# A change to a kernel

A Trainium2 kernel in Tile for eight cores. Each change is traced through the code before it is run; then its result is given, and at the end why.

## The inputs

From the reference program:

~~~python
kernel_name = 'mk_decoder_postln_d1_seqx_r8_e80d7c'
~~~

The reference program's inputs, by name, type and shape, before any split over the cores:

~~~text
x: bfloat16 [8, 256, 128]
ctx_1024: bfloat16 [8, 256, 128]
L0_attn_ln_scale: bfloat16 [128]
L0_attn_ln_bias: bfloat16 [128]
L0_attn_qkv_kernel: bfloat16 [128, 3, 1024]
L0_attn_out_kernel: bfloat16 [1024, 128]
L0_xattn_Wq: bfloat16 [128, 128]
L0_xattn_Wk: bfloat16 [128, 128]
L0_xattn_Wv: bfloat16 [128, 128]
L0_xattn_gru_wih: bfloat16 [384, 128]
L0_xattn_gru_whh: bfloat16 [384, 128]
L0_xattn_gru_bih: bfloat16 [384]
L0_xattn_gru_bhh: bfloat16 [384]
L0_xattn_slot_norm_w: bfloat16 [128]
L0_xattn_input_norm_w: bfloat16 [128]
L0_ffn_w_g: bfloat16 [128, 8]
L0_ffn_c_fc: bfloat16 [8, 128, 512]
L0_ffn_c_proj: bfloat16 [8, 512, 128]
~~~

## The kernel

This version passes the check below.

~~~python
from contextlib import ExitStack
import ml_dtypes
import numpy as np
from concourse import bass, mybir
from concourse.replica_groups import get_cc_xor_peer_info
BF = mybir.dt.bfloat16
F32 = mybir.dt.float32
FR = mybir.dt.float32r
U32 = mybir.dt.uint32
A = mybir.AluOpType
ACT = mybir.ActivationFunctionType
X = mybir.AxisListType.X
SH = ("core_a", "core_b", "hbm")
def input_shard_spec():
    return {"x": (None, SH, None), "ctx_1024": (SH, None, None)}
def _consts():
    q = np.arange(128)
    grp = (q % 32) // 8
    s = q % 8
    k = np.arange(32)
    ml = np.zeros((128, 128), np.float32)
    mr = np.zeros((128, 32), np.float32)
    for b in range(4):
        ml[b] = grp == b
        mr[b] = np.where(k // 8 == b, 0.0, -1e10)
    for a in range(8):
        ml[4 + a] = s == a
        mr[4 + a] = np.where(k % 8 <= a, 0.0, -1e10)
    mr = np.tile(np.repeat(mr, 8, axis=1), (1, 2))
    strict = (q[:, None] < q[None, :]).astype(np.float32)
    incl = (q[:, None] <= q[None, :]).astype(np.float32)
    brow = np.zeros((128, 128), np.float32)
    brow[:2] = 1.0
    e = np.zeros((128, 2), np.float32)
    e[0] = np.float32(ml_dtypes.bfloat16(1e-6))
    e[1] = np.float32(1e-6) - e[0]
    return np.concatenate([np.eye(128, dtype=np.float32), ml, mr, strict, incl, brow, e], axis=1).astype(ml_dtypes.bfloat16)
def kernel(tc, ins, outs):
    nc = tc.nc
    out = outs[0]
    V, S, G, T = nc.vector, nc.scalar, nc.gpsimd, nc.tensor
    i = {k.replace("L0_", ""): v for k, v in ins.items()}
    ctab = nc.inline_tensor(_consts(), name="ctab")
    with tc.sbuf_pool(name="w", bufs=1) as wp, ExitStack() as es:
        pools = ExitStack()
        es.enter_context(pools)
        pp = pools.enter_context(tc.psum_pool(name="ps", bufs=4))
        pd = pools.enter_context(tc.psum_pool(name="pd", bufs=2))
        def sb(shape, dt, name):
            return wp.tile(shape, dt, name=name)
        def ps(name, dt=F32):
            return pp.tile([128, 512 if dt == F32 else 1024], dt, name=name, tag="ps")
        def ps2(name):
            return pd.tile([128, 2, 512], F32, name=name, tag="pd")
        sched = tc.manual_schedule(engines={mybir.EngineType.PE, mybir.EngineType.Activation, mybir.EngineType.DVE, mybir.EngineType.Pool})
        sched.__enter__()
        xs = sb([128, 2, 128], BF, "xs")
        nc.sync.dma_start(out=xs[:], in_=i["x"].rearrange("s (p t) d -> (s p) t d", t=2))
        cb = sb([128, 1154], BF, "cb")
        S.dma_start(out=cb[:], in_=ctab[:, :])
        idn, mL, mR = cb[:, 0:128], cb[:, 128:256], cb[:, 256:768]
        strict, incl, brow, epsr = cb[:, 768:896], cb[:, 896:1024], cb[:, 1024:1152], cb[:, 1152:1154]
        lnr = [sb([2, 128], BF, f"lnr{n}") for n in range(2)]
        lnv = sb([128, 4], F32, "lnv")
        def lnload(n):
            nm = ["attn_ln_scale", "attn_ln_bias", "xattn_slot_norm_w", "xattn_input_norm_w"][n]
            G.dma_start(out=lnr[n // 2][n % 2:n % 2 + 1, :], in_=i[nm].rearrange("(o p) -> o p", o=1))
        def lncols(n):
            p = pp.tile([128, 1024], BF, name=f"plnv{n}", tag="ps")
            T.transpose(p[:, 0:2], lnr[n][:], cb[0:2, 0:2])
            V.tensor_copy(lnv[:, 2 * n:2 * n + 2], p[:, 0:2])
        lnload(0)
        lnload(1)
        wqkv = sb([128, 3, 1024], BF, "wqkv")
        for n, e in enumerate([nc.sync, S, nc.sync]):
            e.dma_start(out=wqkv[:, n], in_=i["attn_qkv_kernel"][:, n])
        ctx = sb([128, 2, 128], BF, "ctx")
        S.dma_start(out=ctx[:], in_=i["ctx_1024"].rearrange("o (p t) d -> (o p) t d", t=2))
        wo = sb([128, 8, 128], BF, "wo")
        nc.sync.dma_start(out=wo[:], in_=i["attn_out_kernel"].rearrange("(t p) d -> p t d", p=128))
        wi = sb([128, 6, 128], BF, "wi")
        S.dma_start(out=wi[:, 0:3], in_=i["xattn_gru_wih"].rearrange("(t p) d -> p t d", p=128))
        nc.sync.dma_start(out=wi[:, 3:6], in_=i["xattn_gru_whh"].rearrange("(t p) d -> p t d", p=128))
        fc = sb([128, 8, 512], BF, "fc")
        pj = sb([128, 8, 4, 128], BF, "pj")
        def ffn_load(h):
            S.dma_start(out=fc[:, 4 * h:4 * h + 4], in_=i["ffn_c_fc"][4 * h:4 * h + 4].rearrange("e d h -> d e h"))
            S.dma_start(out=pj[:, 4 * h:4 * h + 4].rearrange("p e t d -> p (e t) d"),
                        in_=i["ffn_c_proj"][4 * h:4 * h + 4].rearrange("e (t p) d -> p (e t) d", p=128))
        S.preload_act_table(ACT.Exp)
        mhalf = sb([128, 2], F32, "mhalf")
        V.memset(mhalf[:], -0.5)
        ones = sb([128, 512], BF, "ones")
        V.memset(ones[:], 1.0)
        brs = sb([1, 384], BF, "brs")
        bh = sb([128, 384], BF, "bh")
        V.memset(bh[:], 0.0)
        stepf = sb([8, 8], BF, "stepf")
        V.memset(stepf[:], 1.0)
        g = sb([128, 8, 2, 128], BF, "g")
        rhs2 = sb([8, 16], BF, "rhs2")
        V.memset(rhs2[:], 0.0)
        vw = sb([128, 2, 386], BF, "vw")
        V.memset(vw[:, :, 0:2], 1.0)
        V.memset(g[:], 0.0)
        iot = sb([128, 8], F32, "iot")
        G.iota(iot[:], pattern=[[1, 8]], base=0, channel_multiplier=0, allow_small_or_imprecise_dtypes=True)
        G.affine_select(out=stepf[:], in_=stepf[:], pattern=[[1, 8]], compare_op=A.is_gt, fill=0.0, base=0, channel_multiplier=-1)
        w3 = sb([128, 3, 128], BF, "w3")
        wg = sb([128, 8], BF, "wg")
        class LN:
            def __init__(self, src, name, eps, outt):
                self.__dict__.update(src=src, name=name, eps=eps, outt=outt, mv={}, r={})
            def stats(self, t):
                st = sb([128, 6], F32, f"{self.name}st{t}")
                V.bn_stats(out=st[:], in_=self.src[:, t])
                mv = self.mv[t] = sb([128, 2], F32, f"{self.name}mv{t}")
                V.bn_aggr(out=mv[:], in_=st[:])
                ve = sb([128, 1], F32, f"{self.name}ve{t}")
                V.tensor_scalar_add(ve[:], mv[:, 1:2], self.eps)
                r = self.r[t] = sb([128, 1], F32, f"{self.name}r{t}")
                G.tensor_tensor(r[:], ve[:], mhalf[:, 0:1], op=A.pow)
            def stats2(self):
                st = [sb([128, 6], F32, f"{self.name}st{t}") for t in range(2)]
                ve = [sb([128, 1], F32, f"{self.name}ve{t}") for t in range(2)]
                for t in range(2):
                    V.bn_stats(out=st[t][:], in_=self.src[:, t])
                for t in range(2):
                    mv = self.mv[t] = sb([128, 2], F32, f"{self.name}mv{t}")
                    V.bn_aggr(out=mv[:], in_=st[t][:])
                for t in range(2):
                    V.tensor_scalar_add(ve[t][:], self.mv[t][:, 1:2], self.eps)
                    r = self.r[t] = sb([128, 1], F32, f"{self.name}r{t}")
                    G.tensor_tensor(r[:], ve[t][:], mhalf[:, 0:1], op=A.pow)
            def apply(self, t):
                V.tensor_scalar(self.outt[:, t], self.src[:, t], self.mv[t][:, 0:1], self.r[t][:], op0=A.subtract, op1=A.mult)
        L = [ps2(f"L{hf}") for hf in range(2)]
        warm = ps("warm")
        def heat(n, c=512):
            for _ in range(n):
                T.matmul(warm[:, 0:c], lhsT=ones[:, 0:128], rhs=ones[:, 0:c], start=True, stop=True)
        heat(9)
        xn = sb([128, 2, 128], BF, "xn")
        p = ps("pxT", BF)
        xT = sb([128, 2, 16, 8], BF, "xT")
        ln = LN(xs, "l0", 1e-6, xn)
        ln.stats2()
        idr = sb([128, 128], FR, "idr")
        V.tensor_copy(idr[:], idn)
        epsf = sb([128, 2], F32, "epsf")
        V.tensor_copy(epsf[:], epsr)
        for t in range(2):
            ln.apply(t)
            T.transpose(p[:, t * 128:t * 128 + 128], xn[:, t], idn)
        lncols(0)
        for t in range(2):
            V.tensor_scalar(xT[:, t], p[:, t * 128:t * 128 + 128].rearrange("p (s j) -> p j s", s=8),
                            lnv[:, 0:1], lnv[:, 1:2], op0=A.mult, op1=A.add)
        for hf in range(2):
            for par in range(2):
                T.matmul(L[hf][:, par, 0:256], lhsT=mL, rhs=mR[:, 0:256], start=True, stop=False, skip_group_check=True)
        lnload(2)
        lnload(3)
        for n, nm in enumerate(["Wq", "Wk", "Wv"]):
            G.dma_start(out=w3[:, n], in_=i["xattn_" + nm][:, :])
        bih, bhh = i["xattn_gru_bih"], i["xattn_gru_bhh"]
        G.dma_start(out=brs[0:1, 0:384], in_=bih.rearrange("(o p) -> o p", o=1))
        G.dma_start(out=bh[0:1, :], in_=bhh.rearrange("(o p) -> o p", o=1))
        G.dma_start(out=wg[:], in_=i["ffn_w_g"][:, :])
        x1 = sb([128, 2, 128], BF, "x1")
        cnt_all = sb([8, 16], BF, "cnt_all")
        cnt = sb([1, 16], BF, "cnt")
        pid = nc.partition_id()
        before = sb([8, 1], BF, "before")
        cc = es.enter_context(tc.collective(replica_groups=[list(range(8))], shared_outs=[x1[:], cnt_all[:], g[:]], sems=3))
        r1, r2, r3 = cc.sems
        xTf = xT[:].rearrange("p t j s -> p (t j s)")
        qT = sb([128, 8, 256], BF, "qT")
        kTa = sb([128, 8, 256], BF, "kTa")
        va = sb([128, 2, 1024], BF, "va")
        E = sb([128, 2, 2, 32, 8], BF, "E")
        En = sb([128, 2, 2, 32, 8], BF, "En")
        PT = sb([128, 2, 2, 8, 32], BF, "PT")
        nm = sb([128, 2, 2, 8], BF, "nm")
        sm = sb([128, 2, 2, 8], F32, "sm")
        rs = sb([128, 2, 2, 8], BF, "rs")
        def proj_qk(n, engs):
            for w, dst in ((0, qT), (1, kTa)):
                p = ps("pqk")
                for m in range(2):
                    T.matmul(p[:, m * 256:m * 256 + 256], lhsT=wqkv[:, w, (2 * n + m) * 128:(2 * n + m) * 128 + 128], rhs=xTf, start=True, stop=True)
                d = dst[:, 2 * n:2 * n + 2].rearrange("p a b -> p (a b)")
                if engs[w] == "a":
                    S.copy(d, p[:])
                else:
                    V.tensor_copy(d, p[:])
        def proj_v(t, n):
            p = ps("pv")
            T.matmul(p[:], lhsT=xTf[:, t * 128:t * 128 + 128], rhs=wqkv[:, 2, n * 512:n * 512 + 512], start=True, stop=True)
            S.copy(va[:, t, n * 512:n * 512 + 512], p[:])
        def logits(hf):
            for h4 in range(4):
                for t in range(2):
                    for gq in range(4):
                        for par in range(2):
                            c = t * 128 + gq * 32
                            o = L[hf][32 * gq:32 * gq + 32, par, 0:256].rearrange("p (k u) -> p u k", u=8)
                            T.matmul(o[:, t * 4 + h4], lhsT=qT[64 * par:64 * par + 64, hf * 4 + h4, c:c + 32],
                                     rhs=kTa[64 * par:64 * par + 64, hf * 4 + h4, c:c + 32], start=False, stop=False,
                                     skip_group_check=True, tile_position=(64 * par, 32 * gq))
        def mx(hf):
            Lh = L[hf][:, :, 0:256]
            V.tensor_reduce(out=nm[:, hf], in_=Lh.rearrange("p a (k u) -> p a u k", u=8), axis=X, op=A.max, negate=True)
        def sub(hf):
            Lh = L[hf][:, :, 0:256]
            for par in range(2):
                T.matmul(Lh[:, par].rearrange("p (k u) -> p k u", u=8), lhsT=idn,
                         rhs=nm[:, hf, par].unsqueeze(1).to_broadcast([128, 32, 8]), start=False, stop=True, skip_group_check=True)
        def ex(hf):
            S.activation(E[:, hf].rearrange("p a k u -> p a (k u)"), L[hf][:, :, 0:256], ACT.Exp, scale=0.125)
        def norm(hf):
            V.tensor_reduce(out=sm[:, hf], in_=E[:, hf].rearrange("p a k u -> p a u k"), axis=X, op=A.add)
            with nc.allow_low_precision(reason="softmax weights are rounded to bf16"):
                V.reciprocal(rs[:, hf], sm[:, hf])
            for par in range(2):
                V.tensor_tensor(En[:, hf, par], E[:, hf, par], rs[:, hf, par].unsqueeze(1).to_broadcast([128, 32, 8]), op=A.mult)
            V.transpose(PT[:, hf].rearrange("p a u q -> p (a u) q"), En[:, hf].rearrange("p a k u -> p a u k"))
        cms = sb([128, 2], F32, "cms")
        cjunk = sb([128, 128], BF, "cjunk")
        ctn = sb([128, 2, 128], BF, "ctn")
        cr = sb([128, 2], F32, "cr")
        for t in range(2):
            V.tensor_tensor_reduce(cjunk[:], ctx[:, t], ctx[:, t], 1.0 / 128, 1e-6, A.mult, A.add, cms[:, t:t + 1])
        G.tensor_tensor(cr[:], cms[:], mhalf[:], op=A.pow)
        proj_qk(0, "av")
        proj_qk(1, "av")
        ffn_load(0)
        proj_qk(2, "av")
        logits(0)
        mx(0)
        proj_qk(3, "aa")
        sub(0)
        ex(0)
        for t in range(2):
            V.tensor_tensor_reduce(cjunk[:], ctx[:, t], ctx[:, t], 1.0 / 128, 1e-6, A.mult, A.add, cms[:, t:t + 1])
        G.tensor_tensor(cr[:], cms[:], mhalf[:], op=A.pow)
        proj_v(0, 0)
        logits(1)
        norm(0)
        mx(1)
        sub(1)
        ex(1)
        ffn_load(1)
        for t in range(2):
            V.tensor_scalar(ctn[:, t], ctx[:, t], cr[:, t:t + 1], None, op0=A.mult)
        proj_v(0, 1)
        proj_v(1, 0)
        proj_v(1, 1)
        lncols(1)
        pre = pp.tile([128, 1024], BF, name="pre", tag="ps")
        for n in range(6):
            T.transpose(pre[:, n * 128:n * 128 + 128], wi[:, n], idn)
        wT = sb([128, 768], BF, "wT")
        S.copy(wT[:], pre[:, 0:768])
        norm(1)
        pre = pp.tile([128, 1024], BF, name="pre2", tag="ps")
        for t in range(2):
            T.transpose(pre[:, t * 128:t * 128 + 128], ctn[:, t], idn)
        pnT = sb([128, 256], BF, "pnT")
        pA = ps2("pA")
        T.matmul(pA[:, 0, 0:128], lhsT=w3[:, 1], rhs=w3[:, 0], start=True, stop=True)
        T.matmul(pA[:, 0, 128:512], lhsT=w3[:, 2], rhs=wT[:, 0:384], start=True, stop=True)
        AB = sb([128, 512], BF, "AB")
        S.copy(AB[:], pA[:, 0])
        S.activation(pnT[:], pre[:, 0:256], ACT.Copy, scale=lnv[:, 3:4])
        C = [ps(f"C{gq}") for gq in range(4)]
        cT = sb([128, 2, 2, 4, 8, 16], BF, "cT")
        for hf in range(2):
            for t in range(2):
                for h4 in range(4):
                    for par in range(2):
                        for gq in range(4):
                            o = ((hf * 2 + t) * 4 + h4) * 32
                            h = 2 * (hf * 4 + h4) + par
                            T.matmul(C[gq][64 * par:64 * par + 64, o:o + 32], lhsT=va[32 * gq:32 * gq + 32, t, h * 64:h * 64 + 64],
                                     rhs=PT[32 * gq:32 * gq + 32, hf, par, t * 4 + h4], start=True, stop=True,
                                     skip_group_check=True, tile_position=(32 * gq, 64 * par))
            for gq in range(4):
                d = cT[:, hf, :, :, :, 4 * gq:4 * gq + 4].rearrange("p t h s j -> p (t h) j s")
                sr = C[gq][:, hf * 256:hf * 256 + 256].rearrange("p (h j s) -> p h j s", h=8, j=4)
                if gq % 2 and hf == 1:
                    V.tensor_copy(d, sr)
                else:
                    S.copy(d, sr)
        pK = ps2("pK")
        T.matmul(pK[:, 0, 0:256], lhsT=AB[:, 0:128], rhs=pnT[:], start=True, stop=True)
        kT = sb([128, 256], BF, "kT")
        V.tensor_scalar(kT[:], pK[:, 0, 0:256], lnv[:, 2:3], float(128 ** -0.5), op0=A.mult, op1=A.mult)
        pvw = ps2("pvw")
        for t in range(2):
            T.matmul(pvw[:, t, 0:384], lhsT=ones[0:1, 0:128], rhs=brs[0:1, 0:384], start=True, stop=False)
            T.matmul(pvw[:, t, 0:384], lhsT=pnT[:, t * 128:t * 128 + 128], rhs=AB[:, 128:512], start=False, stop=True)
        y1 = sb([128, 2, 128], F32, "y1")
        x1s = sb([128, 2, 128], BF, "x1s")
        ln = LN(y1, "l1", 1e-5, x1s)
        for t in range(2):
            p = ps("po")
            for hf in range(2):
                for h4 in range(4):
                    T.matmul(p[:, 0:128], lhsT=cT[:, hf, t, h4].rearrange("p s j -> p (s j)"), rhs=wo[:, hf * 4 + h4], start=hf + h4 == 0, stop=hf + h4 == 4)
            V.tensor_tensor(y1[:, t], p[:, 0:128], xs[:, t], op=A.add)
        ln.stats2()
        ln.apply(0)
        ln.apply(1)
        n1 = cc.remote_dma_broadcast_einops(x1[:].rearrange("p t d -> p (t d)"), x1s[:].rearrange("p t d -> p (t d)"),
                                            remote_sem=r1, rearrange="R (S p) f -> S (R p) f")
        for t in range(2):
            S.copy(vw[:, t, 2:258], pvw[:, t, 0:256])
            S.activation(vw[:, t, 258:386], pvw[:, t, 256:384], ACT.Copy, scale=2.0)
        epsb = sb([128, 386], BF, "epsb")
        V.tensor_copy(epsb[:, 0:2], epsr)
        pe = ps("pe")
        T.matmul(pe[:, 0:384], lhsT=ones[0:1, 0:128], rhs=brs[0:1, 0:384], start=True, stop=True)
        V.tensor_scalar(epsb[:, 2:258], pe[:, 0:256], epsf[:, 0:1], None, op0=A.mult)
        V.tensor_scalar(epsb[:, 258:386], pe[:, 256:384], epsf[:, 0:1], 2.0, op0=A.mult, op1=A.mult)
        V.tensor_copy(before[:], stepf[:, bass.ds(pid, 1)])
        pools.close()
        pp = pools.enter_context(tc.psum_pool(name="pt", bufs=7))
        wb = pools.enter_context(tc.psum_pool(name="pw", bufs=1))
        warm = wb.tile([128, 512], F32, name="warm2", tag="pw")
        heat(3)
        cc.wait_inc(r1, n1, acquire=[x1[:]])
        h = x1
        junk = sb([128, 128], BF, "junk")
        y2 = sb([128, 2, 128], F32, "y2")
        x2 = sb([128, 2, 128], BF, "x2")
        ln = LN(y2, "l2", 1e-5, x2)
        ms, r, ph = {}, {}, {}
        def rms(it, h, t):
            if t == 0:
                ms[it] = sb([128, 2], F32, f"ms{it}")
                r[it] = sb([128, 2], FR, f"r{it}")
                ph[it] = ps("phT", BF)
            V.tensor_tensor_reduce(junk[:], h[:, t], h[:, t], 1.0 / 128, 1e-6, A.mult, A.add, ms[it][:, t:t + 1])
            G.tensor_tensor(r[it][:, t:t + 1], ms[it][:, t:t + 1], mhalf[:, 0:1], op=A.pow)
            T.transpose(ph[it][:, t * 128:t * 128 + 128], h[:, t], idn)
        for t in range(2):
            rms(0, h, t)
        for it in range(3):
            n_ = f"i{it}"
            hT = sb([128, 256], BF, n_ + "hT")
            S.copy(hT[:], ph[it][:, 0:256])
            psc = [ps(f"psc{mt}") for mt in range(2)]
            for mt in range(2):
                T.matmul(psc[mt][:, 0:256], lhsT=kT[:, mt * 128:mt * 128 + 128], rhs=hT[:], start=True, stop=True)
            sc = sb([128, 512], F32, n_ + "sc")
            for mt in range(2):
                S.copy(sc[:, mt * 256:mt * 256 + 256], psc[mt][:, 0:256])
            prb = ps("prb")
            gh = sb([128, 2, 384], F32, n_ + "gh")
            pgh = [ps(f"pgh{t}") for t in range(2)]
            for t in range(2):
                T.matmul(prb[:, t * 128:t * 128 + 128], lhsT=r[it][:, t:t + 1].to_broadcast([128, 128]), rhs=idr[:], start=True, stop=True)
            for t in range(2):
                T.matmul(pgh[t][:, 0:384], lhsT=brow, rhs=bh[:], start=True, stop=False, skip_group_check=True)
                T.matmul(pgh[t][:, 0:384], lhsT=hT[:, t * 128:t * 128 + 128], rhs=wT[:, 384:768], start=False, stop=True, skip_group_check=True)
                S.copy(gh[:, t], pgh[t][:, 0:384])
            Em = sb([128, 2, 256], BF, n_ + "Em")
            zm = sb([128, 2], F32, n_ + "zm")
            rz = sb([128, 2], F32, n_ + "rz")
            Ep = sb([128, 2, 256], BF, n_ + "Ep")
            pg = [ps(f"pg{t}") for t in range(2)]
            for mt in range(2):
                mxt = sb([128, 2], F32, f"{n_}mx{mt}")
                ss = psc[mt][:, 0:256]
                V.tensor_tensor_reduce(ss, sc[:, mt * 256:mt * 256 + 256], prb[:, 0:256], 1.0, -3.0e38, A.mult, A.max, mxt[:, 0:1])
                V.tensor_scalar(mxt[:, 1:2], mxt[:, 0:1], -1.0, None, op0=A.mult)
                S.activation(Em[:, mt], ss, ACT.Exp, bias=mxt[:, 1:2], accum_out=zm[:, mt:mt + 1])
            for mt in range(2):
                V.reciprocal(rz[:, mt:mt + 1], zm[:, mt:mt + 1])
                V.tensor_scalar(Ep[:, mt], Em[:, mt], rz[:, mt:mt + 1], None, op0=A.mult)
            for t in range(2):
                T.matmul(pg[t][:, 0:386], lhsT=brow, rhs=epsb[:], start=True, stop=False, skip_group_check=True)
            def gx(t, mt, a, b):
                T.matmul(pg[t][:, a:b], lhsT=Ep[:, mt, t * 128:t * 128 + 128], rhs=vw[:, mt, a:b], start=False, stop=mt == 1, skip_group_check=True)
            for a, b in ((0, 258), (258, 386)):
                for t in range(2):
                    gx(t, 0, a, b)
            for t in range(2):
                gx(t, 1, 0, 258)
                gx(t, 1, 258, 386)
            hn_ = sb([128, 2, 128], BF, n_ + "h")
            de = sb([128, 2], F32, n_ + "de")
            tz = sb([128, 2, 256], BF, n_ + "tz")
            P = sb([128, 2, 128], F32, n_ + "P")
            nn = sb([128, 2, 128], BF, n_ + "nn")
            zz = sb([128, 2, 128], BF, n_ + "zz")
            zh = sb([128, 2, 128], BF if it < 2 else F32, n_ + "zh")
            om = sb([128, 2, 128], BF, n_ + "om")
            nw = sb([128, 2, 128], BF, n_ + "nw")
            for t in range(2):
                V.reciprocal(de[:, t:t + 1], pg[t][:, 0:1])
                V.scalar_tensor_tensor(pg[t][:, 2:258], pg[t][:, 2:258], de[:, t:t + 1], gh[:, t, 0:256], op0=A.mult, op1=A.add)
                S.activation(tz[:, t], pg[t][:, 2:258], ACT.Tanh, scale=0.5)
            for t in range(2):
                V.scalar_tensor_tensor(P[:, t], tz[:, t, 0:128], 1.0, gh[:, t, 256:384], op0=A.add, op1=A.mult)
                V.tensor_scalar(zz[:, t], tz[:, t, 128:256], 0.5, 0.5, op0=A.mult, op1=A.add)
                V.scalar_tensor_tensor(pg[t][:, 258:386], pg[t][:, 258:386], de[:, t:t + 1], P[:, t], op0=A.mult, op1=A.add)
                S.activation(nn[:, t], pg[t][:, 258:386], ACT.Tanh, scale=0.5)
                V.tensor_scalar(om[:, t], tz[:, t, 128:256], -0.5, 0.5, op0=A.mult, op1=A.add)
                G.tensor_tensor(zh[:, t], zz[:, t], h[:, t], op=A.mult)
                if it == 2:
                    G.tensor_tensor(zh[:, t], zh[:, t], x1[:, t], op=A.add)
            for t in range(2):
                V.tensor_tensor(nw[:, t], nn[:, t], om[:, t], op=A.mult)
                if it < 2:
                    V.tensor_tensor(hn_[:, t], nw[:, t], zh[:, t], op=A.add)
                    rms(it + 1, hn_, t)
                else:
                    V.tensor_tensor(y2[:, t], nw[:, t], zh[:, t], op=A.add)
                    ln.stats(t)
            h = hn_
        S.preload_act_table(ACT.Gelu)
        for t in range(2):
            ln.apply(t)
        p = ps("px2", BF)
        x2T = sb([128, 256], BF, "x2T")
        for t in range(2):
            T.transpose(p[:, t * 128:t * 128 + 128], x2[:, t], idn)
        V.tensor_copy(x2T[:], p[:, 0:256])
        pl = ps("plog")
        for t in range(2):
            T.matmul(pl[:, t * 8:t * 8 + 8], lhsT=x2T[:, t * 128:t * 128 + 128], rhs=wg[:], start=True, stop=True)
        hTs = {}
        def up(e):
            hT = hTs[e] = sb([128, 4, 256], BF, f"hT{e}")
            for q in range(2):
                p = ps("pfc")
                for m in range(2):
                    T.matmul(p[:, m * 256:m * 256 + 256], lhsT=fc[:, e, (2 * q + m) * 128:(2 * q + m) * 128 + 128], rhs=x2T[:], start=True, stop=True)
                S.activation(hT[:, 2 * q:2 * q + 2].rearrange("p a b -> p (a b)"), p[:], ACT.Gelu)
        def down(e):
            po = ps("ppj")
            for t in range(2):
                for q in range(4):
                    T.matmul(po[:, t * 128:t * 128 + 128], lhsT=hTs[e][:, q, t * 128:t * 128 + 128], rhs=pj[:, e, q], start=q == 0, stop=q == 3)
            return po
        lg = sb([128, 2, 8], F32, "lg")
        V.tensor_copy(lg[:].rearrange("p t e -> p (t e)"), pl[:, 0:16])
        msk = sb([128, 2, 16], BF, "msk")
        pr = sb([128, 2, 2], F32, "pr")
        top = sb([128, 2, 8], F32, "top")
        ix = sb([128, 2, 8], U32, "ix")
        ixf = sb([128, 2, 2], F32, "ixf")
        df = sb([128, 2, 2], F32, "df")
        for t in range(2):
            V.max(out=top[:, t], in_=lg[:, t])
        for t in range(2):
            V.max_index(out=ix[:, t], in_max=top[:, t], in_values=lg[:, t])
        V.tensor_tensor(df[:, :, 0], top[:, :, 0], top[:, :, 1], op=A.subtract)
        V.tensor_copy(ixf[:], ix[:, :, 0:2])
        S.activation(df[:, :, 1], df[:, :, 0], ACT.Tanh, scale=0.5)
        for t in range(2):
            for c in range(2):
                V.tensor_scalar(msk[:, t, c * 8:c * 8 + 8], iot[:], ixf[:, t, c:c + 1], None, op0=A.is_equal)
        up(0)
        pcn = ps("pcn")
        for t in range(2):
            T.matmul(pcn[0:1, 0:16], lhsT=ones[:, 0:1], rhs=msk[:, t], start=t == 0, stop=t == 1)
        up(1)
        V.tensor_copy(cnt[:], pcn[0:1, 0:16])
        n2 = cc.remote_dma_broadcast_einops(cnt_all[:], cnt[:], remote_sem=r2, repeat="R p f -> S (R p) f")
        V.tensor_scalar(pr[:, :, 0], df[:, :, 1], 0.5, 0.5, op0=A.mult, op1=A.add)
        V.tensor_scalar(pr[:, :, 1], df[:, :, 1], -0.5, 0.5, op0=A.mult, op1=A.add)
        pos = {}
        pos[0] = down(0)
        up(2)
        pos[1] = down(1)
        cc.wait_inc(r2, n2, acquire=[cnt_all[:]])
        V.tensor_copy(rhs2[:, 8:16], cnt_all[:, 0:8])
        wts = sb([128, 2, 8], F32, "wts")
        prk = ps("prk")
        for t in range(2):
            o = prk[:, t * 16:t * 16 + 16]
            T.matmul(o, lhsT=strict if t == 0 else incl, rhs=msk[:, 0], start=True, stop=False, skip_group_check=True)
            T.matmul(o, lhsT=strict, rhs=msk[:, 1], start=False, stop=False, skip_group_check=True)
            T.matmul(o, lhsT=before[:, 0:1].to_broadcast([8, 128]), rhs=cnt_all[:], start=False, stop=False, skip_group_check=True)
            T.matmul(o, lhsT=ones[0:8, 0:128], rhs=rhs2[:], start=False, stop=True, skip_group_check=True)
        up(3)
        keep = sb([128, 2, 16], BF, "keep")
        kw = sb([128, 2, 8], F32, "kw")
        for t in range(2):
            V.scalar_tensor_tensor(keep[:, t], prk[:, t * 16:t * 16 + 16], 640.0, msk[:, t], op0=A.is_lt, op1=A.mult)
        for t in range(2):
            V.tensor_scalar(kw[:, t], keep[:, t, 0:8], pr[:, t, 0:1], None, op0=A.mult)
        for t in range(2):
            V.scalar_tensor_tensor(wts[:, t], keep[:, t, 8:16], pr[:, t, 1:2], kw[:, t], op0=A.mult, op1=A.add)
        acc = [x2]
        y = sb([128, 2, 128], BF, "y")
        na = [sb([128, 2, 128], F32, f"acc{e}") for e in range(8)]
        ln = LN(na[7], "l3", 1e-5, y)
        for e in range(8):
            if e >= 2:
                if e + 2 < 8:
                    up(e + 2)
                pos[e] = down(e)
            for t in range(2):
                V.scalar_tensor_tensor(na[e][:, t], pos[e][:, t * 128:t * 128 + 128], wts[:, t, e:e + 1], acc[-1][:, t], op0=A.mult, op1=A.add)
                if e == 7:
                    ln.stats(t)
            acc.append(na[e])
        for t in range(2):
            ln.apply(t)
        S.copy(g[:, 0], y[:])
        sched.__exit__(None, None, None)
        for arm in tc.SwitchCoreId([mybir.EngineType.Pool], n=128):
            me_ = arm.logical % 8
            if me_ == 0:
                tot = sum(bin(get_cc_xor_peer_info(arm.logical + k, k).peer_dma_mask).count("1") for k in range(1, 8))
                cc.wait_inc(r3, tot, acquire=[g[:]])
            else:
                pi = get_cc_xor_peer_info(arm.logical, me_)
                cc.remote_dma(g[:, me_], y[:], remote_sem=r3, pid=pi.peer_pid, routing_id=pi.peer_routing_id, dma_engine_mask=pi.peer_dma_mask)
        es.close()
        for q, e in enumerate([nc.sync, S]):
            e.dma_start(out=out[q * 4:q * 4 + 4].rearrange("b (p q) d -> p b (q d)", q=2),
                        in_=g[:, q * 4:q * 4 + 4].rearrange("p b t d -> p b (t d)"))
~~~

## The check

Each version is built for the chip and then run in the instruction-level simulator with its race detector on. The run must end, and the outputs must be finite and agree with the reference within bounds. A version can fail by a data race, a semaphore race, a deadlock, NaN or inf, wrong values, a read of memory that it has not written, or a refusal by the build. The simulator fills memory that was never written with NaN and refuses most reads of bytes that still belong to an earlier tile. Tile gives a tile its slot at its first write; tiles of one tag take their slots in the order in which the code first writes them, while other ready work may be reordered; a deadlock over slots is found when the kernel is built. The race detector takes semaphore waits and drains, with what follows from them, as order. Queue order serves between TensorE's matmuls and transposes, except in the row-tile case below; on another engine it does not order a compute instruction's write after an earlier compute instruction's read, whatever the distance. It also counts as data races, when nothing orders them, two engines on one PSUM bank and 32-partition quadrant, reads included; two matmuls from different row tiles of one tiling mode into one bank and quadrant; and two Pool instructions in which different Q7 cores both read or both write the same 16 partitions, the cores being counted from each operand's start partition. A wait on an engine's compute instruction covers its earlier compute instructions. Most reads of SBUF or PSUM bytes last written under another tensor's name are refused, padding included.

## Change 1, to the kernel above

~~~diff
--- before.py
+++ after.py
@@ -65,10 +65,6 @@
         def lnload(n):
             nm = ["attn_ln_scale", "attn_ln_bias", "xattn_slot_norm_w", "xattn_input_norm_w"][n]
             G.dma_start(out=lnr[n // 2][n % 2:n % 2 + 1, :], in_=i[nm].rearrange("(o p) -> o p", o=1))
-        def lncols(n):
-            p = pp.tile([128, 1024], BF, name=f"plnv{n}", tag="ps")
-            T.transpose(p[:, 0:2], lnr[n][:], cb[0:2, 0:2])
-            V.tensor_copy(lnv[:, 2 * n:2 * n + 2], p[:, 0:2])
         lnload(0)
         lnload(1)
         wqkv = sb([128, 3, 1024], BF, "wqkv")
@@ -135,11 +131,10 @@
             def apply(self, t):
                 V.tensor_scalar(self.outt[:, t], self.src[:, t], self.mv[t][:, 0:1], self.r[t][:], op0=A.subtract, op1=A.mult)
         L = [ps2(f"L{hf}") for hf in range(2)]
-        warm = ps("warm")
-        def heat(n, c=512):
+        def heat(n, dst, c=512):
             for _ in range(n):
-                T.matmul(warm[:, 0:c], lhsT=ones[:, 0:128], rhs=ones[:, 0:c], start=True, stop=True)
-        heat(9)
+                T.matmul(dst[:, 0:c], lhsT=ones[:, 0:128], rhs=ones[:, 0:c], start=True, stop=True)
+        heat(9, ps("warm"))
         xn = sb([128, 2, 128], BF, "xn")
         p = ps("pxT", BF)
         xT = sb([128, 2, 16, 8], BF, "xT")
@@ -152,7 +147,9 @@
         for t in range(2):
             ln.apply(t)
             T.transpose(p[:, t * 128:t * 128 + 128], xn[:, t], idn)
-        lncols(0)
+            if t == 0:
+                T.transpose(p[:, 256:258], lnr[0][:], cb[0:2, 0:2])
+                V.tensor_copy(lnv[:, 0:2], p[:, 256:258])
         for t in range(2):
             V.tensor_scalar(xT[:, t], p[:, t * 128:t * 128 + 128].rearrange("p (s j) -> p j s", s=8),
                             lnv[:, 0:1], lnv[:, 1:2], op0=A.mult, op1=A.add)
@@ -218,8 +215,9 @@
                          rhs=nm[:, hf, par].unsqueeze(1).to_broadcast([128, 32, 8]), start=False, stop=True, skip_group_check=True)
         def ex(hf):
             S.activation(E[:, hf].rearrange("p a k u -> p a (k u)"), L[hf][:, :, 0:256], ACT.Exp, scale=0.125)
+        def nsum(hf):
+            V.tensor_reduce(out=sm[:, hf], in_=E[:, hf].rearrange("p a k u -> p a u k"), axis=X, op=A.add)
         def norm(hf):
-            V.tensor_reduce(out=sm[:, hf], in_=E[:, hf].rearrange("p a k u -> p a u k"), axis=X, op=A.add)
             with nc.allow_low_precision(reason="softmax weights are rounded to bf16"):
                 V.reciprocal(rs[:, hf], sm[:, hf])
             for par in range(2):
@@ -242,40 +240,31 @@
         sub(0)
         ex(0)
         for t in range(2):
-            V.tensor_tensor_reduce(cjunk[:], ctx[:, t], ctx[:, t], 1.0 / 128, 1e-6, A.mult, A.add, cms[:, t:t + 1])
-        G.tensor_tensor(cr[:], cms[:], mhalf[:], op=A.pow)
+            V.tensor_scalar(ctn[:, t], ctx[:, t], cr[:, t:t + 1], None, op0=A.mult)
         proj_v(0, 0)
         logits(1)
+        nsum(0)
+        mx(1)
         norm(0)
-        mx(1)
+        proj_v(0, 1)
         sub(1)
         ex(1)
         ffn_load(1)
-        for t in range(2):
-            V.tensor_scalar(ctn[:, t], ctx[:, t], cr[:, t:t + 1], None, op0=A.mult)
-        proj_v(0, 1)
         proj_v(1, 0)
         proj_v(1, 1)
-        lncols(1)
-        pre = pp.tile([128, 1024], BF, name="pre", tag="ps")
+        nsum(1)
+        norm(1)
+        pre = pd.tile([128, 2, 1024], BF, name="pre", tag="pd")
         for n in range(6):
-            T.transpose(pre[:, n * 128:n * 128 + 128], wi[:, n], idn)
+            T.transpose(pre[:, 0, n * 128:n * 128 + 128], wi[:, n], idn)
+        for t in range(2):
+            T.transpose(pre[:, 1, t * 128:t * 128 + 128], ctn[:, t], idn)
+        T.transpose(pre[:, 1, 256:258], lnr[1][:], cb[0:2, 0:2])
         wT = sb([128, 768], BF, "wT")
-        S.copy(wT[:], pre[:, 0:768])
-        norm(1)
-        pre = pp.tile([128, 1024], BF, name="pre2", tag="ps")
-        for t in range(2):
-            T.transpose(pre[:, t * 128:t * 128 + 128], ctn[:, t], idn)
-        pnT = sb([128, 256], BF, "pnT")
-        pA = ps2("pA")
-        T.matmul(pA[:, 0, 0:128], lhsT=w3[:, 1], rhs=w3[:, 0], start=True, stop=True)
-        T.matmul(pA[:, 0, 128:512], lhsT=w3[:, 2], rhs=wT[:, 0:384], start=True, stop=True)
-        AB = sb([128, 512], BF, "AB")
-        S.copy(AB[:], pA[:, 0])
-        S.activation(pnT[:], pre[:, 0:256], ACT.Copy, scale=lnv[:, 3:4])
+        S.copy(wT[:], pre[:, 0, 0:768])
         C = [ps(f"C{gq}") for gq in range(4)]
         cT = sb([128, 2, 2, 4, 8, 16], BF, "cT")
-        for hf in range(2):
+        def av(hf):
             for t in range(2):
                 for h4 in range(4):
                     for par in range(2):
@@ -292,17 +281,21 @@
                     V.tensor_copy(d, sr)
                 else:
                     S.copy(d, sr)
-        pK = ps2("pK")
-        T.matmul(pK[:, 0, 0:256], lhsT=AB[:, 0:128], rhs=pnT[:], start=True, stop=True)
-        kT = sb([128, 256], BF, "kT")
-        V.tensor_scalar(kT[:], pK[:, 0, 0:256], lnv[:, 2:3], float(128 ** -0.5), op0=A.mult, op1=A.mult)
-        pvw = ps2("pvw")
-        for t in range(2):
-            T.matmul(pvw[:, t, 0:384], lhsT=ones[0:1, 0:128], rhs=brs[0:1, 0:384], start=True, stop=False)
-            T.matmul(pvw[:, t, 0:384], lhsT=pnT[:, t * 128:t * 128 + 128], rhs=AB[:, 128:512], start=False, stop=True)
+        av(0)
+        pA = pd.tile([128, 2, 512], F32, name="pA", tag="pd")
+        T.matmul(pA[:, 0, 0:128], lhsT=w3[:, 1], rhs=w3[:, 0], start=True, stop=True)
+        T.matmul(pA[:, 0, 128:512], lhsT=w3[:, 2], rhs=wT[:, 0:384], start=True, stop=True)
+        av(1)
+        V.tensor_copy(lnv[:, 2:4], pre[:, 1, 256:258])
+        V.tensor_scalar(lnv[:, 2:3], lnv[:, 2:3], float(128 ** -0.5), None, op0=A.mult)
+        pnT = sb([128, 256], BF, "pnT")
+        S.activation(pnT[:], pre[:, 1, 0:256], ACT.Copy, scale=lnv[:, 3:4])
+        AB = sb([128, 512], BF, "AB")
+        S.copy(AB[:], pA[:, 0])
         y1 = sb([128, 2, 128], F32, "y1")
         x1s = sb([128, 2, 128], BF, "x1s")
         ln = LN(y1, "l1", 1e-5, x1s)
+        heat(1, pA[:, 1])
         for t in range(2):
             p = ps("po")
             for hf in range(2):
@@ -310,6 +303,15 @@
                     T.matmul(p[:, 0:128], lhsT=cT[:, hf, t, h4].rearrange("p s j -> p (s j)"), rhs=wo[:, hf * 4 + h4], start=hf + h4 == 0, stop=hf + h4 == 4)
             V.tensor_tensor(y1[:, t], p[:, 0:128], xs[:, t], op=A.add)
         ln.stats2()
+        pK = pd.tile([128, 2, 512], F32, name="pK", tag="pd")
+        T.matmul(pK[:, 0, 0:256], lhsT=AB[:, 0:128], rhs=pnT[:], start=True, stop=True)
+        kT = sb([128, 256], BF, "kT")
+        S.activation(kT[:], pK[:, 0, 0:256], ACT.Copy, scale=lnv[:, 2:3])
+        pvw = pd.tile([128, 2, 512], F32, name="pvw", tag="pd")
+        for t in range(2):
+            T.matmul(pvw[:, t, 0:384], lhsT=ones[0:1, 0:128], rhs=brs[0:1, 0:384], start=True, stop=False)
+            T.matmul(pvw[:, t, 0:384], lhsT=pnT[:, t * 128:t * 128 + 128], rhs=AB[:, 128:512], start=False, stop=True)
+        T.matmul(pK[:, 1, 0:384], lhsT=ones[0:1, 0:128], rhs=brs[0:1, 0:384], start=True, stop=True)
         ln.apply(0)
         ln.apply(1)
         n1 = cc.remote_dma_broadcast_einops(x1[:].rearrange("p t d -> p (t d)"), x1s[:].rearrange("p t d -> p (t d)"),
@@ -319,16 +321,14 @@
             S.activation(vw[:, t, 258:386], pvw[:, t, 256:384], ACT.Copy, scale=2.0)
         epsb = sb([128, 386], BF, "epsb")
         V.tensor_copy(epsb[:, 0:2], epsr)
-        pe = ps("pe")
-        T.matmul(pe[:, 0:384], lhsT=ones[0:1, 0:128], rhs=brs[0:1, 0:384], start=True, stop=True)
-        V.tensor_scalar(epsb[:, 2:258], pe[:, 0:256], epsf[:, 0:1], None, op0=A.mult)
-        V.tensor_scalar(epsb[:, 258:386], pe[:, 256:384], epsf[:, 0:1], 2.0, op0=A.mult, op1=A.mult)
+        V.tensor_scalar(epsb[:, 2:258], pK[:, 1, 0:256], epsf[:, 0:1], None, op0=A.mult)
+        V.tensor_scalar(epsb[:, 258:386], pK[:, 1, 256:384], epsf[:, 0:1], 2.0, op0=A.mult, op1=A.mult)
         V.tensor_copy(before[:], stepf[:, bass.ds(pid, 1)])
         pools.close()
         pp = pools.enter_context(tc.psum_pool(name="pt", bufs=7))
         wb = pools.enter_context(tc.psum_pool(name="pw", bufs=1))
         warm = wb.tile([128, 512], F32, name="warm2", tag="pw")
-        heat(3)
+        heat(3, warm)
         cc.wait_inc(r1, n1, acquire=[x1[:]])
         h = x1
         junk = sb([128, 128], BF, "junk")
~~~

### Trace

1. Hunks in diff order.
- `lncols` is deleted (it took one `ps` slot per call).
- `heat` takes a destination, and the first call is `heat(9, ps("warm"))`.
- The first LN-vector transpose moves into `pxT` columns 256:258, at t == 0.
- `norm` loses its reduce, which becomes `nsum(hf)` writing `sm[:, hf]`.
- The repeated `cms`/`cr` computation goes, and `ctn` moves up to after `ex(0)`. `mx(1)` now precedes `norm(0)`, and `proj_v(0, 1)` precedes `sub(1)`.
- `pre` becomes `pd.tile([128, 2, 1024], BF)`, holding wi, ctn and `lnr[1]` transposes. `pre2` goes.
- The attention loop becomes `av(hf)`, with `pA` between the two calls. `lnv[:, 2:4]`, `pnT` and `AB` come after `av(1)`, and column 2 is prescaled.
- `heat(1, pA[:, 1])` is added. `pK`, `kT` and `pvw` move after `ln.stats2()`, and `kT` moves to ScalarE.
- `pe` is replaced by `pK[:, 1, 0:384]`. `heat(3, warm)` follows the new signature.

2. `heat` and names. `T.matmul(dst[:, 0:c], ...)` receives a tile, then `pA[:, 1]` (a [128, 512] view), then `warm2`. All are 512 fp32 columns wide, one 2 KiB bank. No call of `lncols` remains: the call before `xT` and the call `lncols(1)` are both deleted. `warm` is not read before `warm = wb.tile(...)`. In `av`, `h`, `o`, `d` and `sr` become local; outer `h` is set later by `h = x1`. This closes.

3. `pxT`. The tile is [128, 1024] bf16, one bank. TensorE order is transpose t=0 into 0:128, `lnr[0]` into 256:258, then t=1 into 128:256. Does the t=1 write meet VectorE's read of `p[:, 256:258]` in the same bank? The t=1 transpose needs `xn[:, 1]`, written by `ln.apply(1)`, which VectorE runs after `V.tensor_copy(lnv[:, 0:2], ...)`. A wait on an engine's compute instruction covers its earlier compute instructions, so read and write are ordered. No cycle appears: the copy waits only on transposes already issued. The 2-element output is an even run at byte 512, which meets the pairing rule for 2-byte transposes that the Trainium skill states in "PSUM — Partial Sum Buffer". `lnr[0]` rows come from `lnload(0)` and `lnload(1)`, ahead of it. `xT` then reads `lnv[:, 0:2]`, written.

4. `nsum`/`norm`. VectorE order is now `ctn`(0,1), `nsum(0)`, `mx(1)`, `norm(0)`, `nsum(1)`, `norm(1)`. `norm(0)` reads `sm[:, 0]`, written by `nsum(0)`; `norm(1)` reads `sm[:, 1]`, written by `nsum(1)`. `nsum(0)` waits on `ex(0)`, itself behind `sub(0)` and `mx(0)`, all earlier. `sub(1)` on TensorE waits for `mx(1)`, which depends on `logits(1)`, issued earlier. `proj_v(0, 1)` between them writes its own `ps` tile and is freed by a ScalarE copy placed before `ex(1)`. No engine waits on something behind its own blocked instruction.

5. `ctn` earlier. It reads `cr`. Does a writer remain after the deletion? Yes: the loop before `proj_qk(0, "av")` writes both `cms` columns, and `G.tensor_tensor(cr[:], cms[:], mhalf[:], op=A.pow)` follows it. The deleted copy recomputed equal values from the same `ctx`. Closed.

6. `pd` slots: two slots of two banks. [128, 2, 1024] bf16 is 4096 bytes per partition, equal to [128, 2, 512] fp32, so the PSUM total stays 4 + 2·2 = 8 banks. First writes run `L0`, `L1`, `pre`, `pA`, `pK`, `pvw`.
- `pre` needs `L0` free: last use `ex(0)`, earlier on ScalarE.
- `pA` needs `L1` free: last use `ex(1)`, before `S.copy(wT...)`.
- `pK` needs `pre` free: readers are the `wT` copy, the `lnv[:, 2:4]` copy and `pnT`, all written before `pK`.
- `pvw` needs `pA` free: the `AB` copy and the heat matmul, both earlier.
Could `AB` or `pnT` wait on something after `pK`? `pnT` waits on `lnv[:, 3:4]`, whose VectorE copy follows the `av(1)` copies; `AB` waits on the two `pA` matmuls, the second of which waits on `wT`. No cycle.

7. `ps` slots. C0..C3 need all four slots. Earlier holders (`warm`, `pxT`, eight `pqk`, four `pv`) are all drained by copies that precede `av(0)`. The two `po` tiles then need two C slots, freed by the `av(1)` copies. Neither waits on later work.

8. `av` and banks. In `av(0)` the row tiles `32 * gq` write separate banks `C[gq]`, so different row tiles do not share a bank. For `av(1)`, matmuls write columns 256:512 of banks whose columns 0:256 ScalarE reads. Tile serializes any same-bank pair of two engines within a tensor, so the matmuls wait for those copies. `pA[:, 0]` lies in another tile. ScalarE's `wT` copy precedes the `pA` matmul that reads it.

9. `pre` bank 1. VectorE reads 256:258 and ScalarE reads 0:256 of the same bank; the Trainium skill in "PSUM — Partial Sum Buffer" counts read against read as a collision. `S.activation(pnT[:], ..., scale=lnv[:, 3:4])` depends on the VectorE copy that fills `lnv[:, 3:4]`, so it runs afterwards. `wT` reads bank 0, another bank. All TensorE writes to bank 1 precede both reads as data dependencies. The in-place `lnv[:, 2:3]` scaling touches a column that `pnT` does not read.

10. `kT` arithmetic. Before: `pK * lnv2 * 128**-0.5`. Now `lnv[:, 2:3]` already carries the factor, and ACT Copy multiplies by it. Nothing else reads column 2. The scale is an fp32 [128, 1] operand, a legal per-partition pointer as "ScalarE: Activation LUTs" in the Trainium skill states. Only fp32 rounding order may differ.

11. `pA[:, 1]` and `pK[:, 1]`. The heat matmul writes `pA` bank 1 while `AB` reads bank 0; nobody reads bank 1. `pK[:, 1, 0:384]` gets the `brs` broadcast with `start=True`, a different bank from `pK[:, 0]`, so no zero region overlaps. The `epsb` instructions read 0:256 and 256:384, all written under that name, from the same product as `pe`. ScalarE's `kT` reads bank 0 meanwhile. `pools.close()` follows those reads in the text.

12. `pvw` operands: `pnT` and `AB[:, 128:512]` are both written earlier; each t has its own bank and its own start. The `vw` copies still come afterwards. The broadcast `n1` and semaphore r1 keep their position after `ln.apply(1)`.

13. Weighing. The riskiest new access is the shared read of `pre` bank 1 by VectorE and ScalarE, closed by `scale=lnv[:, 3:4]`, which makes ScalarE depend on the VectorE read. The slot order of `pd` also resolves without a cycle, and the removed `cr` computation leaves its first writer. No fault was found; the forecast is a pass.

Verdict before the run: it passes the check (chance of passing: 88 in 100).

### Result

The version passed the check.

## Why change 1 passed

A near version deadlocked:

~~~text
concourse.bass_interp.DeadlockException: Deadlock detected!
Tile C3_446 (needed by I-451, InstMatmult from kernel.py::276) is waiting for a slot of tag 'ps' of pool 'ps' (bufs=4); all of that tag's slots are held by C0_443, C1_444, C2_445, warm_150.
If the tiles on a line above must be live at the same time, raise bufs= for their tag or give some of them another tag.
Core 0, ins I-452, InstMatmult from kernel.py::276 deadlocked waiting for instruction I-451, InstMatmult from kernel.py::276 to start in instruction I-452
Core 0, ins I-453, InstMatmult from kernel.py::276 deadlocked waiting for instruction I-452, InstMatmult from kernel.py::276 to start in instruction I-453
[cut]
~~~

From that version to this one:

~~~diff
--- before.py
+++ after.py
@@ -132,9 +132,8 @@
                 V.tensor_scalar(self.outt[:, t], self.src[:, t], self.mv[t][:, 0:1], self.r[t][:], op0=A.subtract, op1=A.mult)
         L = [ps2(f"L{hf}") for hf in range(2)]
-        warm = ps("warm")
-        def heat(n, c=512):
+        def heat(n, dst, c=512):
             for _ in range(n):
-                T.matmul(warm[:, 0:c], lhsT=ones[:, 0:128], rhs=ones[:, 0:c], start=True, stop=True)
-        heat(9)
+                T.matmul(dst[:, 0:c], lhsT=ones[:, 0:128], rhs=ones[:, 0:c], start=True, stop=True)
+        heat(9, ps("warm"))
         xn = sb([128, 2, 128], BF, "xn")
         p = ps("pxT", BF)
@@ -264,5 +263,4 @@
         wT = sb([128, 768], BF, "wT")
         S.copy(wT[:], pre[:, 0, 0:768])
-        heat(2)
         C = [ps(f"C{gq}") for gq in range(4)]
         cT = sb([128, 2, 2, 4, 8, 16], BF, "cT")
@@ -298,5 +296,5 @@
         x1s = sb([128, 2, 128], BF, "x1s")
         ln = LN(y1, "l1", 1e-5, x1s)
-        heat(1)
+        heat(1, pA[:, 1])
         for t in range(2):
             p = ps("po")
@@ -331,5 +329,5 @@
         wb = pools.enter_context(tc.psum_pool(name="pw", bufs=1))
         warm = wb.tile([128, 512], F32, name="warm2", tag="pw")
-        heat(3)
+        heat(3, warm)
         cc.wait_inc(r1, n1, acquire=[x1[:]])
         h = x1
~~~

The change could most easily have broken on the four slots of tag `ps`. `C = [ps(f"C{gq}") for gq in range(4)]` needs all four at once, because the loop over `gq` in `av(0)` writes every C tile before any copy out. So no earlier `ps` tile may have a use left after C's first writes.

In this version `heat(9, ps("warm"))` is the only use of that warm tile, so its slot returns after nine matmuls. The later filler, `heat(1, pA[:, 1])`, writes the idle second bank of `pA`, which sits in tag `pd`.

The near version kept one `warm` tile and called `heat(1)` after `av(1)`. The message lists the holders as C0_443, C1_444, C2_445 and warm_150, with C3_446 waiting. The warm slot could be released only after the `heat(1)` matmul, which TensorE issues behind the blocked matmul I-451: a cycle. Its `heat(2)` stood before the C tiles, so alone it would have blocked nothing.

The kernel before the change also held one `warm`, but its last use there was `heat(9)`. The rule, that a slot stays held until the tile's last use, comes from the message together with the code.

On a chip. No chip run of this version is shown, and a pass in the simulator leaves that open.

The trace in hindsight. The forecast was right. Step 7 decided it: all four `ps` slots must be free for C0..C3. Its "all drained by copies that precede `av(0)`" is false for `warm`, which no copy reads; its slot frees after the nine matmuls of `heat(9, ps("warm"))`. Step 11 places the later heat in `pA` but does not tie this to the slots. Step 6 has "both earlier" right: `heat(1, pA[:, 1])` precedes `pvw`, which takes the slot of `pA`. The pass settles the slot order of both tags, when the kernel is built, and the bank sharing in `pre`, in the simulator.

To carry over. When filler matmuls are added after a point that needs every slot of a tag, check that their destination tile is not an older tile of that same tag, since its last use keeps the slot held.
